# A change to a kernel

A Trainium2 kernel in raw Bass. Each change is traced through the code before it is run; then its result is given, and at the end why.

## The inputs

From the reference program:

~~~python
kernel_name = 'mk_lm_tower_d2_tok_ids256_r4_230e69'
~~~

The reference program's inputs, by name, type and shape:

~~~text
x: int32 [2, 1024]
L0_tok_W: float32 [50257, 64]
L0_attn_Wq: float32 [64, 64]
L0_attn_Wkv: float32 [128, 64]
L0_attn_Wproj: float32 [64, 64]
L0_attn_bproj: float32 [64]
L0_ffn_ln1_w: float32 [64]
L0_ffn_ln2_w: float32 [64]
L0_ffn_wq: float32 [64, 64]
L0_ffn_wk: float32 [32, 64]
L0_ffn_wv: float32 [32, 64]
L0_ffn_wo: float32 [64, 64]
L0_ffn_router_w: float32 [8, 64]
L0_ffn_w1: float32 [8, 170, 64]
L0_ffn_w2: float32 [8, 64, 170]
L0_ffn_w3: float32 [8, 170, 64]
L1_attn_u_w: float32 [192, 64]
L1_attn_u_b: float32 [192]
L1_attn_v_w: float32 [192, 64]
L1_attn_v_b: float32 [192]
L1_attn_o_w: float32 [64, 192]
L1_attn_o_b: float32 [64]
L1_attn_t_w: float32 [64, 64]
L1_attn_t_b: float32 [64]
L1_attn_pos_w: float32 [8, 1]
L1_attn_pos_b: float32 [8]
L1_attn_rpe_lw: float32 [3, 8, 8]
L1_attn_rpe_lb: float32 [3, 8]
L1_attn_out_w: float32 [192, 8]
L1_attn_out_b: float32 [192]
L1_ffn_weight: float32 [64, 64]
L1_ffn_bias: float32 [64]
~~~

## The kernel

This version passes the check below. Parts that the changes do not touch are left out, as marked.

~~~python
from contextlib import ExitStack
import numpy as np
import concourse.bass as bass
from concourse import mybir
F32 = mybir.dt.float32
F32R = mybir.dt.float32r
BF16 = mybir.dt.bfloat16
I32 = mybir.dt.int32
ALU = mybir.AluOpType
ACT = mybir.ActivationFunctionType
AXX = mybir.AxisListType.X
P = 128
B, N, C = 2, 1024, 64
NT = N // P
H1 = 8
NH, NKV, HD = 4, 2, 16
NE, HID = 8, 170
NPAIR = NE // 2
REM = HID - P
D1 = 192
R = 8
LAYERS = 3
L = N // 2
NB = N // L
NW = 3
WINDOW = {(0, 0): 0, (0, 1): 1, (1, 0): 2, (1, 1): 0}
NU = L // 2 // P
NM = L // P
NK = L // P
GR = R + 1
NEG = -1.0e30
TERMS_Q = [0, 0, 0, 1, 1, 2]
TERMS_K = [0, 1, 2, 0, 1, 0]
MROW = 16 * len(TERMS_Q)
KROWS = MROW + 3
TOPK_OFF = float(NE)
ROW_CHUNKS = [(hh, i, c) for hh in range(NH) for i in range(NT) for c in range(i // 4 + 1)]
EARLY = 12
WIDE = len(ROW_CHUNKS) + EARLY
def row_bank(n):
    return n % 6 if n < WIDE else n % 2
def row_free(n):
    return n - 5 if n < WIDE + 2 else n - 1
def col_heads(j):
    return [(hh,) for hh in range(NH)] if j < 4 else [(0, 1), (2, 3)]
COL_STEPS = [(j, heads) for j in range(NT) for heads in col_heads(j)]
def col_steps(b, j):
    return b * len(COL_STEPS) + sum(len(col_heads(i)) for i in range(j + 1))
WCOLS = {}
# ... lines 50 to 56 left out
WTOT = _at
RCOLS = {}
# ... lines 59 to 63 left out
RTOT = _at
ECOLS = {}
# ... lines 66 to 69 left out
ETOT = _at
NSPLIT = ECOLS["rt"][1]
def spread(v, dim, n):
    v = v.unsqueeze(dim)
    shape = list(v.shape)
    shape[dim] = n
    return v.broadcast_to(shape)
def build(nc, idx, emb, pe, wpack, rpack, epack, ident, bfc, rope, tm, tu, tk, scr_q, scr_k, out):
    with ExitStack() as ctx:
        def sb(name, shape, dt=F32):
            return ctx.enter_context(nc.sbuf_tensor(name, shape, dt))
        def sem(name):
            return ctx.enter_context(nc.semaphore(name))
        ps = ctx.enter_context(nc.psum_tensor("ps", [P, 8, 512], F32))
# ... lines 84 to 87 left out
        idt = sb("idt", [P, P])
# ... lines 89 to 93 left out
        xc = sb("xc", [P, NT, B, C])
        sq = sb("sq", [P, NT, B, C])
        x1 = sb("x1", [P, NT, B, C])
        xT = sb("xT", [P, N])
        st = sb("st", [P, 12, NT * B])
        rw = sb("rw", [P, 8, NT * B * NE])
        def W(name, lo=0, hi=None):
            a, b = WCOLS[name]
            return w[:, a + lo:(b if hi is None else a + hi)]
        def RP(name):
            a, b = RCOLS[name]
            return rp[:, a:b]
        def E(name, lo=0, hi=None):
            a, b = ECOLS[name]
            return ew[:, a - NSPLIT + lo:(b if hi is None else a + hi) - NSPLIT]
        def EP(piece, name, lo, hi):
            a = ECOLS[name][0]
            return piece[:, a + lo:a + hi]
        mask_ts, mask_st, ident_b = bfc_s[:, 0:P], bfc_s[:, P:2 * P], bfc_s[:, 2 * P:3 * P]
        def selw(b, pr):
            a = 3 * P + (b * NPAIR + pr) * P
            return bfc_s[:, a:a + P]
# ... lines 116 to 130 left out
        _, _, _, pieces_q, pieces_k, e_raw = plan(arena, ([B * NH, N], BF16), ([B * NKV, N], BF16), ([B, N], F32),
                                                  ([3, N], BF16), ([3, N], BF16), ([NSPLIT], F32))
# ... lines 133 to 137 left out
        us, vs, osp, prd = plan(arena, ([NT, 384], F32), ([NT, 384], F32), ([NB * NK, 2, 384], F32), ([4, 2, 384], F32))
        _, yT3 = plan(arena, ([NT, 384], F32), ([NT, 3, P], F32))
        gt2 = sb("gt2", [P, P])
        af = sb("af", [P, NK, 2, NW, D1])
        afx = sb("afx", [P, 2, NW, D1])
        cbd = sb("cbd", [P, 144])
        tmp = sb("tmp", [P, N])
# ... lines 145 to 149 left out
        with ExitStack() as experts:
            e_hi, e_lo, xs = (experts.enter_context(nc.sbuf_tensor(n, sh, F32R)) for n, sh in (
                ("e_hi", [P, NSPLIT]), ("e_lo", [P, NSPLIT]), ("xs", [P, B, N])))
        share = sb("share", [P, 2 * NSPLIT + B * N])
        pe_s, va1, kf1, qf1, qr, kr_, gt, rh, geo = plan(
            share, ([NT, C], F32), ([NT, 132], F32), ([NT, B, C], F32), ([N], F32), ([N], F32), ([N], F32),
            ([2, L], F32), ([4, 2 * P], F32), ([2, NM, 32], F32))
        kr = kr_[0:64]
        veo, y3, ssum = plan(share, ([2, NB, NU, 384], F32), ([2, 384], F32), ([2 * NB, 2, 384], F32))
        ld_idx, ld_pe, ld_rp, ld_id, ld_w, ld_bf, ld_rope, ld_m, ld_e, ld_u, ld_k = (
            sem(n) for n in ("ld_idx", "ld_pe", "ld_rp", "ld_id", "ld_w", "ld_bf", "ld_rope", "ld_m", "ld_e", "ld_u", "ld_k"))
        gathered = sem("gathered")
        dve_chain, act_chain, pool_chain = sem("dve_chain"), sem("act_chain"), sem("pool_chain")
        names = {}
        def S(name):
            if name not in names:
                names[name] = sem(name)
            return names[name]
        def mm(o, l, r, start=True, stop=True, **kw):
            return nc.tensor.matmul(o, l, r, start=start, stop=stop, **kw)
        block = ctx.enter_context(nc.Block())
        @block.sync
        def _(sp):
# ... lines 173 to 176 left out
            sp.dma_start(w[:], wpack).then_inc(ld_w, 16)
            sp.dma_start(rope_s[:], rope).then_inc(ld_rope, 16)
            sp.dma_start(bfc_s[:], bfc).then_inc(ld_bf, 16)
            sp.wait_ge(gathered, 16 * NT * B)
            for s in range(2):
                sp.dma_start(tm_s[:, s], tm[s]).then_inc(ld_m, 16)
            sp.dma_start(ew[:], epack[:, NSPLIT:ETOT]).then_inc(ld_e, 16)
            sp.wait_ge(S("gf"), 3)
            sp.dma_start(e_raw, epack[:, 0:NSPLIT]).then_inc(ld_e, 16)
            sp.wait_ge(S("k_pieces"), 2)
            sp.dma_start(scr_q.rearrange("s p t -> p s t"), pieces_q).then_inc(S("scr_written"), 16)
            sp.dma_start(scr_k.rearrange("s p t -> p s t"), pieces_k[0:64]).then_inc(S("scr_written"), 16)
            sp.wait_ge(S("scr_written"), 32)
            for n, pc in enumerate(TERMS_Q):
                sp.dma_start(qst[16 * n:16 * n + 16], scr_q[pc].rearrange("(g d) t -> d g t", d=HD)).then_inc(S("stacks"), 16)
            for n, pc in enumerate(TERMS_K):
                sp.dma_start(kst[16 * n:16 * n + 16], scr_k[pc].rearrange("(g d) t -> d g t", d=HD)).then_inc(S("stacks"), 16)
            for s in range(2):
                sp.dma_start(tu_s[:, s], tu[s]).then_inc(ld_u, 16)
            for s in range(2):
                sp.dma_start(tk_s[:, s], tk[s]).then_inc(ld_k, 16)
            for b in range(B):
                sp.wait_ge(S("max_pieces"), b + 1)
                for pc in range(3):
                    sp.dma_start(qst[MROW + pc:MROW + pc + 1, b * NH:(b + 1) * NH, :],
# ... lines 202 to 206 left out
        def _(pool):
            def step(ins):
                chain[0] += 1
                ins.then_inc(pool_chain, 1)
                pool.wait_ge(pool_chain, chain[0])
# ... lines 212 to 229 left out
            for t in range(4):
                b, hf = t // 2, t % 2
                for pr in range(NPAIR):
# ... lines 233 to 235 left out
                    if pr == 0:
                        nc.gpsimd.tensor_copy(z, zp_[:, n % 2, :]).then_inc(S("zsum"), 1)
                    else:
                        pool.wait_ge(S("zsum"), n)
                        nc.gpsimd.tensor_tensor(z, z, zp_[:, n % 2, :], ALU.add).then_inc(S("zsum"), 1)
            pool.wait_ge(S("uv_silu"), NT)
            for i in range(NB):
                hi, lo = vs[:, 4 * i:4 * i + 2], vs[:, 4 * i + 2:4 * i + 4]
                nc.gpsimd.tensor_tensor(veo[:, 1, i], hi, lo, ALU.subtract).then_inc(S("odd"), 1)
            for n in range(NB * NK):
                kt, i = n // NB, n % NB
                for o in range(NB):
# ... lines 248 to 259 left out
        def _(pe):
            def transposes(src, banks, ready, value, done):
                pe.wait_ge(ready, value)
                for j in range(NT):
                    ins = nc.tensor.transpose(ps[:, banks + j // 4, (j % 4) * P:(j % 4 + 1) * P],
                                              src[:, j].rearrange("p b c -> p (b c)"), idt[:])
                    if j % 4 == 3:
                        ins.then_inc(done, 1)
            pe.wait_ge(ld_rp, 16)
            pe.wait_ge(ld_id, 16)
            for i in range(LAYERS + 1):
                pe.wait_ge(S("r_sq"), i + 1)
                mm(ps[:, 0, 0:2 * P], RP("ones"), rh[:, 1]).then_inc(S("r_ss"), 1)
                pe.wait_ge(S("r_act"), i + 1)
                if i < LAYERS:
                    mm(ps[:, 1, 0:2 * P], RP("l%d" % i), rh[:, 3]).then_inc(S("r_lin"), 1)
            nc.tensor.transpose(ps[:, 1, 0:P], rh[:, 3, 0:P], idt[:])
            nc.tensor.transpose(ps[:, 1, P:2 * P], rh[:, 3, P:2 * P], idt[:]).then_inc(S("r_T"), 1)
            transposes(sq, 2, S("n1"), 1, S("T1"))
            pe.wait_ge(ld_w, 16)
            pe.wait_ge(S("xT1"), 2)
            for c in range(2):
                mm(ps[:, 4 + c], W("q1"), xT[:, c * 512:(c + 1) * 512]).then_inc(S("q1"), 1)
            pe.wait_ge(S("geo_done"), 1)
            KVB = (0, 1, 2, 3)
            for j in range(NT):
                mm(ps[:, KVB[j // 2], (j % 2) * 256:(j % 2 + 1) * 256], xT[:, j * P:(j + 1) * P], W("kv1")).then_inc(S("kv1"), 1)
# ... lines 287 to 301 left out
                ins = mm(ps[:, j // 4, (j % 4) * P:(j % 4 + 1) * P], xT[:, j * P:(j + 1) * P], W("proj1"))
            ins.then_inc(S("o1"), 1)
            pe.wait_ge(ld_m, 32)
            pe.wait_ge(S("geo_done"), 1)
            pe.wait_ge(S("xT1b"), 2)
            for s in range(2):
                for q in range(NM):
                    ins = mm(ps[32 * q:32 * q + 32, 4 + s], geo[:, s, q, :], tm_s[:, s, q, :], tile_position=(0, 32 * q))
                ins.then_inc(S("gf"), 1)
            for q in range(NM):
                a = RCOLS["alt"][0] + 2 * q
                ins = mm(ps[32 * q:32 * q + 32, 6, 0:2], geo[:, 0, q, :], rp[:, a:a + 2], tile_position=(0, 32 * q))
            ins.then_inc(S("gf"), 1)
            pe.wait_ge(S("gt_done"), 4)
            transposes(sq, 2, S("n2"), 1, S("T2"))
            pe.wait_ge(S("xT2"), 2)
            for name, bank, rows in (("q2", 4, P), ("q2r", 6, P), ("k2", 0, 64), ("k2r", 2, 64)):
                for c in range(2):
                    ins = mm(ps[0:rows, bank + c], W(name), xT[:, c * 512:(c + 1) * 512])
                ins.then_inc(S("qk2"), 1)
            pe.wait_ge(S("qrot"), 1)
            for j in range(NT):
                ins = mm(ps[:, 4, j * 64:(j + 1) * 64], xT[:, j * P:(j + 1) * P], W("v2"))
            ins.then_inc(S("v2"), 1)
            pe.wait_ge(S("krot"), 1)
            for n in range(2 * NK + 1):
                lhs = gt2[:] if n == 2 * NK else gt[:, 1 - n % 2, n // 2 * P:(n // 2 + 1) * P]
                banks = (0, 2, 6)[n % 3]
                if n >= 3:
                    pe.wait_ge(S("af_done"), n - 2)
                for x in range(2):
                    ins = mm(ps[:, banks + x, 0:288], lhs, RP("outw")[:, x * 288:(x + 1) * 288])
                ins.then_inc(S("afp"), 1)
            pe.wait_ge(S("stacks"), 12 * 16)
            pe.wait_ge(S("k_ones"), 1)
            pe.wait_ge(S("af_done"), 2 * NK + 2)
            pe.wait_ge(ld_bf, 16)
            def score_rows(b, n):
# ... lines 340 to 381 left out
            def y_transposes(b, bank):
                pe.wait_ge(S("yT%d" % b), 2)
                for j in range(NT):
                    ins = nc.tensor.transpose(ps[:, bank + j // 4, (j % 4) * P:(j % 4 + 1) * P], yT[:, b, j * P:(j + 1) * P], idt[:])
                ins.then_inc(S("yTT"), 1)
# ... lines 387 to 485 left out
            pe.wait_ge(S("xT3"), 4)
            def uv(n):
                tile = n % NT
                at = (tile // 4) * L + (1 - tile // 2 % 2) * (L // 2) + tile % 2 * P
                bank = 4 + n % 4 if n < NT else tile
                mm(ps[:, bank, 0:384], xT[:, at:at + P], W(("v3", "u3")[n // NT])).then_inc(S("uv"), 1)
            for n in range(NT):
                if n >= 4:
                    pe.wait_ge(S("uv_read"), n - 3)
                uv(n)
            pe.wait_ge(ld_u, 32)
            pe.wait_ge(S("even"), NB)
            pe.wait_ge(S("odd"), NB)
            pe.wait_ge(S("T3_read"), 1)
            for n in range(NB * NK):
                kt, i = n // NB, n % NB
                if n >= 4:
                    pe.wait_ge(S("spec_read"), n - 3)
                for s in range(2):
                    for u in range(NU):
                        ins = mm(ps[:, 2 * (n % 4) + s, 0:384], tu_s[:, s, u, kt * P:(kt + 1) * P], veo[:, s, i, u, :],
                                 start=(u == 0), stop=(u == NU - 1))
                ins.then_inc(S("spec"), 1)
            for n in range(NT, 2 * NT):
                pe.wait_ge(S("spec_read"), NB * NK - 3 + (n - NT) // 2)
                uv(n)
            pe.wait_ge(ld_k, 32)
            pe.wait_ge(S("uv_read"), 2 * NT)
            def back_transposes(unit):
                for k in range(2):
                    n = 2 * unit + k
                    pe.wait_ge(S("y3"), n + 1)
                    if n >= 2:
                        pe.wait_ge(S("yT3"), n - 1)
                    for c in range(3):
                        ins = nc.tensor.transpose(ps[:, n % 2, c * P:(c + 1) * P],
                                                  y3[:, n % 2, c * P:(c + 1) * P], idt[:])
                    ins.then_inc(S("yTp"), 1)
            def output_projection(blk):
                pe.wait_ge(S("yT3"), 2 * NU * (blk + 1))
                for jj in range(4):
                    n = 2 * (2 * blk + jj - 2) if jj >= 2 else 2 * (2 * blk + 1 - jj) + 1
                    for c in range(3):
                        ins = mm(ps[:, 2 + blk, jj * P:(jj + 1) * P], yT3[:, n, c, :], W("o3", c * P, (c + 1) * P),
                                 start=(c == 0), stop=(c == 2))
                ins.then_inc(S("o3"), 1)
# ... lines 532 to 558 left out
        def _(act):
            chain = [0]
            def step(ins):
                chain[0] += 1
                ins.then_inc(act_chain, 1)
                act.wait_ge(act_chain, chain[0])
            def evac(bank, done_wait, value, out_sem, scale=None):
                act.wait_ge(done_wait, value)
                if scale is None:
                    nc.scalar.copy(xT[:, 0:512], ps[:, bank]).then_inc(out_sem, 1)
                else:
                    nc.scalar.activation(xT[:, 0:512], ps[:, bank], ACT.Copy, scale=scale).then_inc(out_sem, 1)
            loads = [0]
            def next_function(func):
                nc.scalar.activation(unused[:, loads[0]:loads[0] + 1], idt[0:1, 0:1], func).then_inc(S("tables"), 1)
                loads[0] += 1
            act.wait_ge(ld_id, 16)
            next_function(ACT.Sqrt)
            act.wait_ge(ld_rp, 16)
            nc.scalar.activation(rh[:, 0], RP("lag"), ACT.Identity, scale=RP("pw"), bias=RP("pb")).then_inc(S("r_h"), 1)
            for i in range(LAYERS + 1):
                act.wait_ge(S("r_ss"), i + 1)
                if i >= 1:
                    act.wait_ge(S("r_act"), i)
                nc.scalar.activation(rh[:, 2], ps[:, 0, 0:2 * P], ACT.Sqrt, scale=1.0 / R).then_inc(S("r_rms"), 1)
                if i < LAYERS:
                    act.wait_ge(S("r_lin"), i + 1)
                    nc.scalar.activation(rh[:, 0], ps[:, 1, 0:2 * P], ACT.Identity, bias=RP("b%d" % i)).then_inc(S("r_h"), 1)
            act.wait_ge(S("var1"), 1)
            nc.scalar.activation(st[:, 3], st[:, 2], ACT.Sqrt).then_inc(S("std1"), 1)
            next_function(ACT.Exp)
            evac(2, S("T1"), 1, S("xT1"))
            act.wait_ge(S("qmin"), 1)
            nc.scalar.activation(qf1[:], tmp[:], ACT.Exp).then_inc(S("qexp"), 1)
            act.wait_ge(S("kmin"), 1)
            nc.scalar.activation(kf1[:], kf1[:], ACT.Exp).then_inc(S("kexp"), 1)
# ... lines 595 to 599 left out
            for s in range(2):
                act.wait_ge(S("gf"), s + 1)
                nc.scalar.copy(gt[:, s], ps[:, 4 + s]).then_inc(S("gt_done"), 1)
            nc.scalar.copy(gt2[:, 1:P], ps[:, 4, 1:P]).then_inc(S("gt_done"), 1)
            act.wait_ge(S("gf"), 3)
            nc.scalar.copy(gt2[:, 0:1], ps[:, 6, 0:1]).then_inc(S("gt_done"), 1)
            act.wait_ge(S("var2"), 1)
            nc.scalar.activation(st[:, 3], st[:, 2], ACT.Sqrt).then_inc(S("std2"), 1)
            act.wait_ge(S("msq2"), 1)
            nc.scalar.activation(st[:, 6], st[:, 5], ACT.Sqrt).then_inc(S("rms2"), 1)
            next_function(ACT.Exp)
            evac(2, S("T2"), 1, S("xT2"), scale=W("ln1"))
            act.wait_ge(S("v2"), 1)
            act.wait_ge(S("va2_ones"), 1)
            nc.scalar.copy(va2[:, :, :, :, 0:HD],
                           ps[:, 4].rearrange("p (j b k d) -> p j b k d", j=NT, b=B, k=NKV)).then_inc(S("va2"), 1)
            for n in range(2 * NK + 1):
                act.wait_ge(S("afp"), n + 1)
                dst = afx[:, 1] if n == 2 * NK else af[:, n // 2, n % 2]
                banks = (0, 2, 6)[n % 3]
                nc.scalar.copy(dst.rearrange("p d c -> p (d c)").rearrange("p (x c) -> p x c", x=2),
                               ps[:, banks:banks + 2, 0:288]).then_inc(S("af_done"), 1)
            act.wait_ge(S("af_done"), 1)
            nc.scalar.copy(afx[:, 0], af[:, 0, 0]).then_inc(S("af_done"), 1)
            for b in range(B):
                for step_n, (j, heads) in enumerate(COL_STEPS):
# ... lines 626 to 672 left out
            def y_columns(n):
                act.wait_ge(S("yTp"), n + 1)
                src = ps[:, n % 2, 0:384].rearrange("p (c t) -> p c t", c=3)
                nc.scalar.copy(yT3[:, n], src[:, :, ::-1] if n % 2 else src).then_inc(S("yT3"), 1)
# ... lines 677 to 702 left out
        def _(dve):
            V = nc.vector
            chain = [0]
            def step(ins):
                chain[0] += 1
                ins.then_inc(dve_chain, 1)
                dve.wait_ge(dve_chain, chain[0])
            def evac(bank, done_wait, value, out_sem, scale=None):
                dve.wait_ge(done_wait, value)
                if scale is None:
                    V.tensor_copy(xT[:, 512:N], ps[:, bank]).then_inc(out_sem, 1)
                else:
                    V.tensor_scalar(xT[:, 512:N], ps[:, bank], scale, None, ALU.mult).then_inc(out_sem, 1)
            def per_token(v):
                return spread(v, 2, C)
            def flat3(t):
                return t[:].rearrange("p j b c -> p (j b) c")
            def flat2(t):
                return t[:].rearrange("p j b c -> p (j b c)")
            def centre(var_sem):
                step(V.tensor_reduce(st[:, 0], flat3(h), AXX, ALU.add))
                step(V.tensor_scalar(st[:, 0], st[:, 0], 1.0 / C, None, ALU.mult))
                step(V.tensor_tensor(flat3(xc), flat3(h), per_token(st[:, 0]), ALU.subtract))
                step(V.tensor_tensor(flat2(sq), flat2(xc), flat2(xc), ALU.mult))
                step(V.tensor_reduce(st[:, 1], flat3(sq), AXX, ALU.add))
                step(V.tensor_scalar(st[:, 1], st[:, 1], 1.0 / C, None, ALU.mult))
                V.tensor_scalar(st[:, 2], st[:, 1], 1e-5, None, ALU.add).then_inc(var_sem, 1)
            def weigh(n):
                dve.wait_ge(S("wb"), n + 1)
                dve.wait_ge(S("down"), n + 1)
                if n >= 2:
                    dve.wait_ge(S("zsum"), n - 1)
                V.tensor_tensor(zp_[:, n % 2], ps[:, 6], wb[:, n % 2], ALU.mult).then_inc(S("zpair"), 1)
            dve.wait_ge(ld_rp, 16)
            for i in range(LAYERS + 1):
                dve.wait_ge(S("r_h"), i + 1)
                if i >= 1:
                    dve.wait_ge(S("r_ss"), i)
                V.tensor_tensor(rh[:, 1], rh[:, 0], rh[:, 0], ALU.mult).then_inc(S("r_sq"), 1)
                dve.wait_ge(S("r_rms"), i + 1)
                step(V.tensor_scalar(rh[:, 2], rh[:, 2], 1e-8, None, ALU.add))
                step(V.reciprocal(rh[:, 2], rh[:, 2]))
                V.scalar_tensor_tensor(out=rh[:, 3], in0=rh[:, 0], scalar=0.0, in1=rh[:, 2], op0=ALU.max,
                                       op1=ALU.mult).then_inc(S("r_act"), 1)
            dve.wait_ge(S("r_T"), 1)
            dve.wait_ge(S("geo_ones"), 1)
            step(V.tensor_copy(rh[:, 1], ps[:, 1, 0:2 * P]))
            for d in range(NW):
                plus, minus = (rh[:, 1, (2 * d + sd) * 32:(2 * d + sd + 1) * 32].rearrange("p (q r) -> p q r", r=R)
                               for sd in range(2))
                step(V.tensor_tensor(geo[:, 0, :, d * GR:d * GR + R], plus, minus, ALU.add))
                step(V.tensor_tensor(geo[:, 1, :, d * GR:d * GR + R], plus, minus, ALU.subtract))
            dve.wait_ge(gathered, 16 * NT * B)
            dve.wait_ge(ld_pe, 16)
            for b in range(B):
                ins = V.tensor_tensor(h[:, :, b, :], xc[:, :, b, :], pe_s[:], ALU.add)
                step(ins)
            centre(S("var1"))
            dve.wait_ge(S("std1"), 1)
            step(V.reciprocal(st[:, 4], st[:, 3]))
            V.tensor_tensor(flat3(sq), flat3(xc), per_token(st[:, 4]), ALU.mult).then_inc(S("n1"), 1)
            evac(3, S("T1"), 2, S("xT1"))
            dve.wait_ge(S("xT1"), 2)
            V.tensor_copy(st[:, 0], st[:, 4]).then_inc(S("geo_done"), 1)
            dve.wait_ge(S("q1"), 2)
            qps = ps[:, 4:6].rearrange("p a t -> p (a t)")
            V.tensor_scalar(tmp[:], qps, 0.0, None, ALU.min).then_inc(S("qmin"), 1)
            dve.wait_ge(S("kv1"), NT)
            kps = ps[:, 0:4].rearrange("p a (g k c) -> p (a g) k c", g=4, k=2)[:, :, 0, :]
            V.tensor_scalar(kf1.rearrange("p j b c -> p (j b) c"), kps, 0.0, None, ALU.min).then_inc(S("kmin"), 1)
            dve.wait_ge(S("kexp"), 1)
            V.scalar_tensor_tensor(out=kf1.rearrange("p j b c -> p (j b) c"), in0=kps, scalar=0.0, in1=kf1.rearrange("p j b c -> p (j b) c"), op0=ALU.max,
                                   op1=ALU.add).then_inc(S("kf1"), 1)
            dve.wait_ge(S("qexp"), 1)
            V.scalar_tensor_tensor(out=qf1[:], in0=qps, scalar=0.0, in1=qf1[:], op0=ALU.max, op1=ALU.add).then_inc(S("qf1"), 1)
            dve.wait_ge(S("ctx1"), 1)
            dve.wait_ge(ld_w, 16)
# ... lines 780 to 799 left out
            V.tensor_scalar(st[:, 5], st[:, 5], 1e-6, None, ALU.add).then_inc(S("msq2"), 1)
            step(V.tensor_tensor(flat3(x1), flat3(xc), per_token(st[:, 4]), ALU.mult))
            dve.wait_ge(S("rms2"), 1)
            step(V.reciprocal(st[:, 7], st[:, 6]))
            V.tensor_tensor(flat3(sq), flat3(x1), per_token(st[:, 7]), ALU.mult).then_inc(S("n2"), 1)
            evac(3, S("T2"), 2, S("xT2"), scale=W("ln1"))
            dve.wait_ge(ld_rope, 16)
            dve.wait_ge(S("qk2"), 1)
            step(V.tensor_tensor(qr[:], ps[:, 4:6].rearrange("p a t -> p (a t)"), rope_s[:, 0], ALU.mult))
            dve.wait_ge(S("qk2"), 2)
            V.tensor_tensor(tmp[:], ps[:, 6:8].rearrange("p a t -> p (a t)"), rope_s[:, 1], ALU.mult).then_inc(S("qrot"), 1)
            dve.wait_ge(S("qrot"), 1)
            step(V.tensor_tensor(qr[:], qr[:], tmp[:], ALU.add))
            dve.wait_ge(S("qk2"), 4)
            step(V.tensor_tensor(kr[:], ps[0:64, 0:2].rearrange("p a t -> p (a t)"), rope_s[0:64, 0], ALU.mult))
            V.tensor_tensor(tmp[0:64], ps[0:64, 2:4].rearrange("p a t -> p (a t)"), rope_s[0:64, 1], ALU.mult).then_inc(S("krot"), 1)
            dve.wait_ge(S("krot"), 1)
            V.tensor_tensor(kr[:], kr[:], tmp[0:64], ALU.add).then_inc(S("qrot"), 1)
            dve.wait_ge(S("qrot"), 2)
            dve.wait_ge(S("gf"), 3)
            for x, pcs in ((qr, pieces_q), (kr, pieces_k[0:64])):
                t = tmp[:] if x is qr else tmp[0:64]
                step(V.tensor_copy(pcs[:, 0], x[:]))
                step(V.tensor_tensor(t, x[:], pcs[:, 0], ALU.subtract))
                step(V.tensor_copy(pcs[:, 1], t))
                V.tensor_tensor(pcs[:, 2], t, pcs[:, 1], ALU.subtract).then_inc(S("k_pieces"), 1)
            dve.wait_ge(ld_e, 32)
            dve.wait_ge(S("af_done"), 2 * NK + 2)
            V.tensor_copy(e_hi[:], e_raw).then_inc(S("e_split"), 1)
            dve.wait_ge(S("e_split"), 1)
            V.tensor_tensor(e_lo[:], e_raw, e_hi[:].bitcast(F32), ALU.subtract).then_inc(S("e_split"), 1)
            def maxima(b):
                mx = rw[:, b, 0:32]
# ... lines 833 to 943 left out
            dve.wait_ge(S("xT3"), 4)
            V.tensor_copy(st[:, 8], st[:, 4]).then_inc(S("T3_read"), 1)
            def uv_bias(n):
                dve.wait_ge(S("uv"), n + 1)
                bank = 4 + n % 4 if n < NT else n % NT
                dst = (vs if n < NT else us)[:, n % NT]
                V.tensor_tensor(dst, ps[:, bank, 0:384], W("vb" if n < NT else "ub"), ALU.add).then_inc(S("uv_read"), 1)
            for n in range(NT):
                uv_bias(n)
            dve.wait_ge(S("uv_silu"), NT)
            for i in range(NB):
                V.tensor_tensor(veo[:, 0, i], vs[:, 4 * i:4 * i + 2], vs[:, 4 * i + 2:4 * i + 4], ALU.add).then_inc(S("even"), 1)
            def spectra(kt, o):
                q = NB * (NB * kt + 1) + o
                dve.wait_ge(S("part"), 2 * (q + 1))
                V.tensor_tensor(osp[:, o * NK + kt], osp[:, o * NK + kt], ssum[:, (kt % 2) * NB + o],
                                ALU.add).then_inc(S("spectra"), 1)
            dve.wait_ge(S("af_done"), 2 * NK + 2)
            for n in range(NB * NK):
                kt, i = n // NB, n % NB
# ... lines 964 to 974 left out
                dve.wait_ge(S("prd"), NB * (n + 1))
                V.tensor_copy(st[:, 9, 0:1], st[:, 4, 0:1]).then_inc(S("spec_read"), 1)
                if i == 0 and kt >= 1:
                    for o in range(NB):
                        spectra(kt - 1, o)
            for n in range(NT, 2 * NT):
                uv_bias(n)
            for o in range(NB):
                spectra(NK - 1, o)
            step(V.tensor_tensor(flat2(h), flat2(h), flat2(x1), ALU.add))
# ... lines 985 to 1023 left out
def positions():
    pos = np.arange(N, dtype=np.float32)[:, None]
    d = np.arange(C)
    inv = np.power(np.float32(10000.0), -((d - d % 2).astype(np.float32) / np.float32(C))).astype(np.float32)
    ang = (pos * inv).astype(np.float32).astype(np.float64)
    pe = np.where(d % 2 == 0, np.sin(ang), np.cos(ang)).astype(np.float32)
    return np.ascontiguousarray(pe.reshape(NT, P, C).transpose(1, 0, 2))
def rope_tables():
    inv = (1.0 / 10000.0 ** (np.arange(0, HD, 2, dtype=np.float32) / HD)).astype(np.float32)
    f = np.outer(np.arange(N, dtype=np.float32), inv).astype(np.float32)
    emb = np.concatenate([f, f], -1)
    sign = np.where(np.arange(HD) < HD // 2, -1.0, 1.0).astype(np.float32)
    t = np.stack([np.tile(np.cos(emb).T, (P // HD, 1)), np.tile((np.sin(emb) * sign).T, (P // HD, 1))], 1)
    return np.ascontiguousarray(t.astype(np.float32))
# ... lines 1038 to 1053 left out
def kernel(**inputs):
# ... lines 1055 to 1059 left out
    def twice(m):
        k, n = m.shape
        o = np.zeros((2 * k, 2 * n), f32)
        o[:k, :n] = m
        o[k:, n:] = m
        return o
# ... lines 1066 to 1068 left out
    def put(name, m):
        lo, hi = WCOLS[name]
        wp[:m.shape[0], lo:hi] = m.reshape(m.shape[0], -1)
    rows = lambda v, n=1: np.broadcast_to(np.tile(v, n)[None], (P, v.size * n))
# ... lines 1073 to 1094 left out
    put("ln1", np.tile(a["L0_ffn_ln1_w"], 2)[:, None])
# ... lines 1096 to 1098 left out
    put("eidx", np.broadcast_to(np.tile(np.arange(NE) + NE, 16).astype(f32)[None], (P, P)))
    tm, tu, tk, alt = fourier_tables()
    rp = np.zeros((P, RTOT), f32)
    def rput(name, m):
        lo, hi = RCOLS[name]
        rp[:, lo:hi] = m
# ... lines 1105 to 1111 left out
    for i in range(LAYERS):
# ... lines 1113 to 1116 left out
        rput("b%d" % i, np.tile(a["L1_attn_rpe_lb"][i], groups)[:, None])
    rput("pw", np.tile(a["L1_attn_pos_w"][:, 0], groups)[:, None])
    rput("pb", np.tile(a["L1_attn_pos_b"], groups)[:, None])
# ... lines 1120 to 1161 left out
    args = {n: nc.dram_tensor(n, v.shape, mybir.dt.from_np(v.dtype), kind="ExternalInput").ap() for n, v in arrays.items()}
    args["scr_q"] = nc.dram_tensor("scr_q", (3, P, N), BF16, kind="Internal").ap()
    args["scr_k"] = nc.dram_tensor("scr_k", (3, 64, N), BF16, kind="Internal").ap()
    args["out"] = nc.dram_tensor("out", (P, NT * B * C), F32, kind="ExternalOutput").ap()
# ... lines 1166 to 1170 left out
~~~

## The check

Each version is built for the chip and then run in the instruction-level simulator with its race detector on. The run must end, and the outputs must be finite and agree with the reference within bounds. A version can fail by a data race, a semaphore race, a deadlock, NaN or inf, wrong values, a read of memory that it has not written, or a refusal by the build. The simulator fills memory that was never written with NaN and refuses most reads of bytes that still belong to an earlier tile.

## Change 1, to the kernel above

~~~diff
--- before.py
+++ after.py
@@ -27,6 +27,7 @@
 NU = L // 2 // P
 NM = L // P
 NK = L // P
+EARLY_AF = 7
 GR = R + 1
 NEG = -1.0e30
 TERMS_Q = [0, 0, 0, 1, 1, 2]
@@ -183,12 +184,14 @@
             sp.dma_start(ew[:], epack[:, NSPLIT:ETOT]).then_inc(ld_e, 16)
             sp.wait_ge(S("gf"), 3)
             sp.dma_start(e_raw, epack[:, 0:NSPLIT]).then_inc(ld_e, 16)
+            sp.wait_ge(S("k_pieces"), 1)
+            sp.dma_start(scr_q.rearrange("s p t -> p s t"), pieces_q).then_inc(S("scr_q_written"), 16)
             sp.wait_ge(S("k_pieces"), 2)
-            sp.dma_start(scr_q.rearrange("s p t -> p s t"), pieces_q).then_inc(S("scr_written"), 16)
-            sp.dma_start(scr_k.rearrange("s p t -> p s t"), pieces_k[0:64]).then_inc(S("scr_written"), 16)
-            sp.wait_ge(S("scr_written"), 32)
+            sp.dma_start(scr_k.rearrange("s p t -> p s t"), pieces_k[0:64]).then_inc(S("scr_k_written"), 16)
+            sp.wait_ge(S("scr_q_written"), 16)
             for n, pc in enumerate(TERMS_Q):
                 sp.dma_start(qst[16 * n:16 * n + 16], scr_q[pc].rearrange("(g d) t -> d g t", d=HD)).then_inc(S("stacks"), 16)
+            sp.wait_ge(S("scr_k_written"), 16)
             for n, pc in enumerate(TERMS_K):
                 sp.dma_start(kst[16 * n:16 * n + 16], scr_k[pc].rearrange("(g d) t -> d g t", d=HD)).then_inc(S("stacks"), 16)
             for s in range(2):
@@ -239,9 +242,7 @@
                         pool.wait_ge(S("zsum"), n)
                         nc.gpsimd.tensor_tensor(z, z, zp_[:, n % 2, :], ALU.add).then_inc(S("zsum"), 1)
             pool.wait_ge(S("uv_silu"), NT)
-            for i in range(NB):
-                hi, lo = vs[:, 4 * i:4 * i + 2], vs[:, 4 * i + 2:4 * i + 4]
-                nc.gpsimd.tensor_tensor(veo[:, 1, i], hi, lo, ALU.subtract).then_inc(S("odd"), 1)
+            nc.gpsimd.tensor_tensor(veo[:, 1, 1], vs[:, 4:6], vs[:, 6:8], ALU.subtract).then_inc(S("odd"), 1)
             for n in range(NB * NK):
                 kt, i = n // NB, n % NB
                 for o in range(NB):
@@ -270,17 +271,17 @@
             for i in range(LAYERS + 1):
                 pe.wait_ge(S("r_sq"), i + 1)
                 mm(ps[:, 0, 0:2 * P], RP("ones"), rh[:, 1]).then_inc(S("r_ss"), 1)
-                pe.wait_ge(S("r_act"), i + 1)
                 if i < LAYERS:
+                    pe.wait_ge(S("r_act"), i + 1)
                     mm(ps[:, 1, 0:2 * P], RP("l%d" % i), rh[:, 3]).then_inc(S("r_lin"), 1)
-            nc.tensor.transpose(ps[:, 1, 0:P], rh[:, 3, 0:P], idt[:])
-            nc.tensor.transpose(ps[:, 1, P:2 * P], rh[:, 3, P:2 * P], idt[:]).then_inc(S("r_T"), 1)
             transposes(sq, 2, S("n1"), 1, S("T1"))
             pe.wait_ge(ld_w, 16)
             pe.wait_ge(S("xT1"), 2)
             for c in range(2):
                 mm(ps[:, 4 + c], W("q1"), xT[:, c * 512:(c + 1) * 512]).then_inc(S("q1"), 1)
-            pe.wait_ge(S("geo_done"), 1)
+            pe.wait_ge(S("r_act"), LAYERS + 1)
+            nc.tensor.transpose(ps[:, 7, 0:P], rh[:, 3, 0:P], idt[:])
+            nc.tensor.transpose(ps[:, 7, P:2 * P], rh[:, 3, P:2 * P], idt[:]).then_inc(S("r_T"), 1)
             KVB = (0, 1, 2, 3)
             for j in range(NT):
                 mm(ps[:, KVB[j // 2], (j % 2) * 256:(j % 2 + 1) * 256], xT[:, j * P:(j + 1) * P], W("kv1")).then_inc(S("kv1"), 1)
@@ -302,7 +303,7 @@
                 ins = mm(ps[:, j // 4, (j % 4) * P:(j % 4 + 1) * P], xT[:, j * P:(j + 1) * P], W("proj1"))
             ins.then_inc(S("o1"), 1)
             pe.wait_ge(ld_m, 32)
-            pe.wait_ge(S("geo_done"), 1)
+            pe.wait_ge(S("geo_done"), 2 * NW)
             pe.wait_ge(S("xT1b"), 2)
             for s in range(2):
                 for q in range(NM):
@@ -313,6 +314,16 @@
                 ins = mm(ps[32 * q:32 * q + 32, 6, 0:2], geo[:, 0, q, :], rp[:, a:a + 2], tile_position=(0, 32 * q))
             ins.then_inc(S("gf"), 1)
             pe.wait_ge(S("gt_done"), 4)
+            def transfer(n, bank):
+                lhs = gt2[:] if n == 2 * NK else gt[:, 1 - n % 2, n // 2 * P:(n // 2 + 1) * P]
+                for x in range(2):
+                    ins = mm(ps[:, bank + x, 0:288], lhs, RP("outw")[:, x * 288:(x + 1) * 288])
+                ins.then_inc(S("afp"), 1)
+            for n in range(EARLY_AF):
+                if n >= 3:
+                    pe.wait_ge(S("af_done"), n - 2)
+                transfer(n, (2, 6, 4)[n % 3])
+            pe.wait_ge(S("af_done"), EARLY_AF)
             transposes(sq, 2, S("n2"), 1, S("T2"))
             pe.wait_ge(S("xT2"), 2)
             for name, bank, rows in (("q2", 4, P), ("q2r", 6, P), ("k2", 0, 64), ("k2r", 2, 64)):
@@ -324,14 +335,8 @@
                 ins = mm(ps[:, 4, j * 64:(j + 1) * 64], xT[:, j * P:(j + 1) * P], W("v2"))
             ins.then_inc(S("v2"), 1)
             pe.wait_ge(S("krot"), 1)
-            for n in range(2 * NK + 1):
-                lhs = gt2[:] if n == 2 * NK else gt[:, 1 - n % 2, n // 2 * P:(n // 2 + 1) * P]
-                banks = (0, 2, 6)[n % 3]
-                if n >= 3:
-                    pe.wait_ge(S("af_done"), n - 2)
-                for x in range(2):
-                    ins = mm(ps[:, banks + x, 0:288], lhs, RP("outw")[:, x * 288:(x + 1) * 288])
-                ins.then_inc(S("afp"), 1)
+            for n in range(EARLY_AF, 2 * NK + 1):
+                transfer(n, 2 * (n - EARLY_AF))
             pe.wait_ge(S("stacks"), 12 * 16)
             pe.wait_ge(S("k_ones"), 1)
             pe.wait_ge(S("af_done"), 2 * NK + 2)
@@ -489,16 +494,24 @@
                 at = (tile // 4) * L + (1 - tile // 2 % 2) * (L // 2) + tile % 2 * P
                 bank = 4 + n % 4 if n < NT else tile
                 mm(ps[:, bank, 0:384], xT[:, at:at + P], W(("v3", "u3")[n // NT])).then_inc(S("uv"), 1)
-            for n in range(NT):
-                if n >= 4:
+            for n in range(2 * NT):
+                if 4 <= n < NT:
                     pe.wait_ge(S("uv_read"), n - 3)
+                if n == NT:
+                    pe.wait_ge(S("T3_read"), 1)
+                if n >= NT + 4:
+                    pe.wait_ge(S("uv_read"), n - 7)
                 uv(n)
             pe.wait_ge(ld_u, 32)
-            pe.wait_ge(S("even"), NB)
-            pe.wait_ge(S("odd"), NB)
-            pe.wait_ge(S("T3_read"), 1)
             for n in range(NB * NK):
                 kt, i = n // NB, n % NB
+                if n < 4:
+                    pe.wait_ge(S("uv_read"), NT + 2 * n + 2)
+                if n == 0:
+                    pe.wait_ge(S("even"), 2)
+                if n == 1:
+                    pe.wait_ge(S("even"), 3)
+                    pe.wait_ge(S("odd"), 1)
                 if n >= 4:
                     pe.wait_ge(S("spec_read"), n - 3)
                 for s in range(2):
@@ -506,11 +519,8 @@
                         ins = mm(ps[:, 2 * (n % 4) + s, 0:384], tu_s[:, s, u, kt * P:(kt + 1) * P], veo[:, s, i, u, :],
                                  start=(u == 0), stop=(u == NU - 1))
                 ins.then_inc(S("spec"), 1)
-            for n in range(NT, 2 * NT):
-                pe.wait_ge(S("spec_read"), NB * NK - 3 + (n - NT) // 2)
-                uv(n)
             pe.wait_ge(ld_k, 32)
-            pe.wait_ge(S("uv_read"), 2 * NT)
+            pe.wait_ge(S("spec_read"), NB * NK)
             def back_transposes(unit):
                 for k in range(2):
                     n = 2 * unit + k
@@ -576,16 +586,17 @@
             next_function(ACT.Sqrt)
             act.wait_ge(ld_rp, 16)
             nc.scalar.activation(rh[:, 0], RP("lag"), ACT.Identity, scale=RP("pw"), bias=RP("pb")).then_inc(S("r_h"), 1)
-            for i in range(LAYERS + 1):
+            for i in range(LAYERS):
                 act.wait_ge(S("r_ss"), i + 1)
                 if i >= 1:
                     act.wait_ge(S("r_act"), i)
                 nc.scalar.activation(rh[:, 2], ps[:, 0, 0:2 * P], ACT.Sqrt, scale=1.0 / R).then_inc(S("r_rms"), 1)
-                if i < LAYERS:
-                    act.wait_ge(S("r_lin"), i + 1)
-                    nc.scalar.activation(rh[:, 0], ps[:, 1, 0:2 * P], ACT.Identity, bias=RP("b%d" % i)).then_inc(S("r_h"), 1)
+                act.wait_ge(S("r_lin"), i + 1)
+                nc.scalar.activation(rh[:, 0], ps[:, 1, 0:2 * P], ACT.Identity, bias=RP("b%d" % i)).then_inc(S("r_h"), 1)
             act.wait_ge(S("var1"), 1)
             nc.scalar.activation(st[:, 3], st[:, 2], ACT.Sqrt).then_inc(S("std1"), 1)
+            act.wait_ge(S("r_ss"), LAYERS + 1)
+            nc.scalar.activation(rh[:, 2], ps[:, 0, 0:2 * P], ACT.Sqrt, scale=1.0 / R).then_inc(S("r_rms"), 1)
             next_function(ACT.Exp)
             evac(2, S("T1"), 1, S("xT1"))
             act.wait_ge(S("qmin"), 1)
@@ -603,22 +614,36 @@
             nc.scalar.copy(gt2[:, 1:P], ps[:, 4, 1:P]).then_inc(S("gt_done"), 1)
             act.wait_ge(S("gf"), 3)
             nc.scalar.copy(gt2[:, 0:1], ps[:, 6, 0:1]).then_inc(S("gt_done"), 1)
-            act.wait_ge(S("var2"), 1)
-            nc.scalar.activation(st[:, 3], st[:, 2], ACT.Sqrt).then_inc(S("std2"), 1)
-            act.wait_ge(S("msq2"), 1)
-            nc.scalar.activation(st[:, 6], st[:, 5], ACT.Sqrt).then_inc(S("rms2"), 1)
+            def af_copy(n, bank):
+                act.wait_ge(S("afp"), n + 1)
+                dst = afx[:, 1] if n == 2 * NK else af[:, n // 2, n % 2]
+                nc.scalar.copy(dst.rearrange("p d c -> p (d c)").rearrange("p (x c) -> p x c", x=2),
+                               ps[:, bank:bank + 2, 0:288]).then_inc(S("af_done"), 1)
+            for n in range(EARLY_AF):
+                af_copy(n, (2, 6, 4)[n % 3])
+                if n == 2:
+                    act.wait_ge(S("var2"), 1)
+                    nc.scalar.activation(st[:, 3], st[:, 2], ACT.Sqrt).then_inc(S("std2"), 1)
+                if n == 4:
+                    act.wait_ge(S("msq2"), 1)
+                    nc.scalar.activation(st[:, 6], st[:, 5], ACT.Sqrt).then_inc(S("rms2"), 1)
             next_function(ACT.Exp)
             evac(2, S("T2"), 1, S("xT2"), scale=W("ln1"))
+            act.wait_ge(S("gf"), 3)
+            act.wait_ge(S("qrot"), 2)
+            nc.scalar.copy(pieces_q[:, 0], qr[:]).then_inc(S("rounded"), 1)
+            act.wait_ge(S("qrot"), 3)
+            nc.scalar.copy(pieces_k[0:64, 0], kr[:]).then_inc(S("rounded"), 1)
+            act.wait_ge(S("rest"), 1)
+            nc.scalar.copy(pieces_q[:, 1], tmp[:]).then_inc(S("rounded"), 1)
+            act.wait_ge(S("rest"), 2)
+            nc.scalar.copy(pieces_k[0:64, 1], qf1[0:64]).then_inc(S("rounded"), 1)
             act.wait_ge(S("v2"), 1)
             act.wait_ge(S("va2_ones"), 1)
             nc.scalar.copy(va2[:, :, :, :, 0:HD],
                            ps[:, 4].rearrange("p (j b k d) -> p j b k d", j=NT, b=B, k=NKV)).then_inc(S("va2"), 1)
-            for n in range(2 * NK + 1):
-                act.wait_ge(S("afp"), n + 1)
-                dst = afx[:, 1] if n == 2 * NK else af[:, n // 2, n % 2]
-                banks = (0, 2, 6)[n % 3]
-                nc.scalar.copy(dst.rearrange("p d c -> p (d c)").rearrange("p (x c) -> p x c", x=2),
-                               ps[:, banks:banks + 2, 0:288]).then_inc(S("af_done"), 1)
+            for n in range(EARLY_AF, 2 * NK + 1):
+                af_copy(n, 2 * (n - EARLY_AF))
             act.wait_ge(S("af_done"), 1)
             nc.scalar.copy(afx[:, 0], af[:, 0, 0]).then_inc(S("af_done"), 1)
             for b in range(B):
@@ -734,39 +759,46 @@
                     dve.wait_ge(S("zsum"), n - 1)
                 V.tensor_tensor(zp_[:, n % 2], ps[:, 6], wb[:, n % 2], ALU.mult).then_inc(S("zpair"), 1)
             dve.wait_ge(ld_rp, 16)
-            for i in range(LAYERS + 1):
+            def square(i):
                 dve.wait_ge(S("r_h"), i + 1)
                 if i >= 1:
                     dve.wait_ge(S("r_ss"), i)
                 V.tensor_tensor(rh[:, 1], rh[:, 0], rh[:, 0], ALU.mult).then_inc(S("r_sq"), 1)
+            def normalise(i):
                 dve.wait_ge(S("r_rms"), i + 1)
                 step(V.tensor_scalar(rh[:, 2], rh[:, 2], 1e-8, None, ALU.add))
                 step(V.reciprocal(rh[:, 2], rh[:, 2]))
                 V.scalar_tensor_tensor(out=rh[:, 3], in0=rh[:, 0], scalar=0.0, in1=rh[:, 2], op0=ALU.max,
                                        op1=ALU.mult).then_inc(S("r_act"), 1)
+            for i in range(LAYERS):
+                square(i)
+                if i < LAYERS - 1:
+                    normalise(i)
+            dve.wait_ge(gathered, 16 * NT * B)
+            dve.wait_ge(ld_pe, 16)
+            V.tensor_tensor(h[:, :, 0, :], xc[:, :, 0, :], pe_s[:], ALU.add).then_inc(S("embedded"), 1)
+            V.tensor_tensor(h[:, :, 1, :], xc[:, :, 1, :], pe_s[:], ALU.add).then_inc(S("embedded"), 1)
+            normalise(LAYERS - 1)
+            dve.wait_ge(S("embedded"), 2)
+            centre(S("var1"))
+            square(LAYERS)
+            dve.wait_ge(S("std1"), 1)
+            step(V.reciprocal(st[:, 4], st[:, 3]))
+            V.tensor_tensor(flat3(sq), flat3(xc), per_token(st[:, 4]), ALU.mult).then_inc(S("n1"), 1)
+            normalise(LAYERS)
+            evac(3, S("T1"), 2, S("xT1"))
+            dve.wait_ge(S("xT1"), 2)
+            dve.wait_ge(S("q1"), 2)
+            qps = ps[:, 4:6].rearrange("p a t -> p (a t)")
+            V.tensor_scalar(tmp[:], qps, 0.0, None, ALU.min).then_inc(S("qmin"), 1)
             dve.wait_ge(S("r_T"), 1)
             dve.wait_ge(S("geo_ones"), 1)
-            step(V.tensor_copy(rh[:, 1], ps[:, 1, 0:2 * P]))
+            step(V.tensor_copy(rh[:, 1], ps[:, 7, 0:2 * P]))
             for d in range(NW):
                 plus, minus = (rh[:, 1, (2 * d + sd) * 32:(2 * d + sd + 1) * 32].rearrange("p (q r) -> p q r", r=R)
                                for sd in range(2))
-                step(V.tensor_tensor(geo[:, 0, :, d * GR:d * GR + R], plus, minus, ALU.add))
-                step(V.tensor_tensor(geo[:, 1, :, d * GR:d * GR + R], plus, minus, ALU.subtract))
-            dve.wait_ge(gathered, 16 * NT * B)
-            dve.wait_ge(ld_pe, 16)
-            for b in range(B):
-                ins = V.tensor_tensor(h[:, :, b, :], xc[:, :, b, :], pe_s[:], ALU.add)
-                step(ins)
-            centre(S("var1"))
-            dve.wait_ge(S("std1"), 1)
-            step(V.reciprocal(st[:, 4], st[:, 3]))
-            V.tensor_tensor(flat3(sq), flat3(xc), per_token(st[:, 4]), ALU.mult).then_inc(S("n1"), 1)
-            evac(3, S("T1"), 2, S("xT1"))
-            dve.wait_ge(S("xT1"), 2)
-            V.tensor_copy(st[:, 0], st[:, 4]).then_inc(S("geo_done"), 1)
-            dve.wait_ge(S("q1"), 2)
-            qps = ps[:, 4:6].rearrange("p a t -> p (a t)")
-            V.tensor_scalar(tmp[:], qps, 0.0, None, ALU.min).then_inc(S("qmin"), 1)
+                V.tensor_tensor(geo[:, 0, :, d * GR:d * GR + R], plus, minus, ALU.add).then_inc(S("geo_done"), 1)
+                V.tensor_tensor(geo[:, 1, :, d * GR:d * GR + R], plus, minus, ALU.subtract).then_inc(S("geo_done"), 1)
             dve.wait_ge(S("kv1"), NT)
             kps = ps[:, 0:4].rearrange("p a (g k c) -> p (a g) k c", g=4, k=2)[:, :, 0, :]
             V.tensor_scalar(kf1.rearrange("p j b c -> p (j b) c"), kps, 0.0, None, ALU.min).then_inc(S("kmin"), 1)
@@ -809,20 +841,21 @@
             dve.wait_ge(S("qk2"), 2)
             V.tensor_tensor(tmp[:], ps[:, 6:8].rearrange("p a t -> p (a t)"), rope_s[:, 1], ALU.mult).then_inc(S("qrot"), 1)
             dve.wait_ge(S("qrot"), 1)
-            step(V.tensor_tensor(qr[:], qr[:], tmp[:], ALU.add))
+            V.tensor_tensor(qr[:], qr[:], tmp[:], ALU.add).then_inc(S("qrot"), 1)
+            dve.wait_ge(S("qrot"), 2)
             dve.wait_ge(S("qk2"), 4)
             step(V.tensor_tensor(kr[:], ps[0:64, 0:2].rearrange("p a t -> p (a t)"), rope_s[0:64, 0], ALU.mult))
             V.tensor_tensor(tmp[0:64], ps[0:64, 2:4].rearrange("p a t -> p (a t)"), rope_s[0:64, 1], ALU.mult).then_inc(S("krot"), 1)
             dve.wait_ge(S("krot"), 1)
             V.tensor_tensor(kr[:], kr[:], tmp[0:64], ALU.add).then_inc(S("qrot"), 1)
-            dve.wait_ge(S("qrot"), 2)
-            dve.wait_ge(S("gf"), 3)
-            for x, pcs in ((qr, pieces_q), (kr, pieces_k[0:64])):
-                t = tmp[:] if x is qr else tmp[0:64]
-                step(V.tensor_copy(pcs[:, 0], x[:]))
-                step(V.tensor_tensor(t, x[:], pcs[:, 0], ALU.subtract))
-                step(V.tensor_copy(pcs[:, 1], t))
+            dve.wait_ge(S("qrot"), 3)
+            for n, (x, pcs, t) in enumerate(((qr[:], pieces_q, tmp[:]), (kr[:], pieces_k[0:64], qf1[0:64]))):
+                dve.wait_ge(S("rounded"), n + 1)
+                V.tensor_tensor(t, x, pcs[:, 0], ALU.subtract).then_inc(S("rest"), 1)
+            for n, (pcs, t) in enumerate(((pieces_q, tmp[:]), (pieces_k[0:64], qf1[0:64]))):
+                dve.wait_ge(S("rounded"), n + 3)
                 V.tensor_tensor(pcs[:, 2], t, pcs[:, 1], ALU.subtract).then_inc(S("k_pieces"), 1)
+            dve.wait_ge(S("k_pieces"), 2)
             dve.wait_ge(ld_e, 32)
             dve.wait_ge(S("af_done"), 2 * NK + 2)
             V.tensor_copy(e_hi[:], e_raw).then_inc(S("e_split"), 1)
@@ -948,11 +981,12 @@
                 bank = 4 + n % 4 if n < NT else n % NT
                 dst = (vs if n < NT else us)[:, n % NT]
                 V.tensor_tensor(dst, ps[:, bank, 0:384], W("vb" if n < NT else "ub"), ALU.add).then_inc(S("uv_read"), 1)
-            for n in range(NT):
+            for n in range(2 * NT):
                 uv_bias(n)
             dve.wait_ge(S("uv_silu"), NT)
-            for i in range(NB):
-                V.tensor_tensor(veo[:, 0, i], vs[:, 4 * i:4 * i + 2], vs[:, 4 * i + 2:4 * i + 4], ALU.add).then_inc(S("even"), 1)
+            V.tensor_tensor(veo[:, 0, 0], vs[:, 0:2], vs[:, 2:4], ALU.add).then_inc(S("even"), 1)
+            V.tensor_tensor(veo[:, 1, 0], vs[:, 0:2], vs[:, 2:4], ALU.subtract).then_inc(S("even"), 1)
+            V.tensor_tensor(veo[:, 0, 1], vs[:, 4:6], vs[:, 6:8], ALU.add).then_inc(S("even"), 1)
             def spectra(kt, o):
                 q = NB * (NB * kt + 1) + o
                 dve.wait_ge(S("part"), 2 * (q + 1))
@@ -977,8 +1011,6 @@
                 if i == 0 and kt >= 1:
                     for o in range(NB):
                         spectra(kt - 1, o)
-            for n in range(NT, 2 * NT):
-                uv_bias(n)
             for o in range(NB):
                 spectra(NK - 1, o)
             step(V.tensor_tensor(flat2(h), flat2(h), flat2(x1), ALU.add))
~~~

### Trace

1. Diff in order.
- EARLY_AF = 7.
- SP: `scr_written` splits into `scr_q_written` and `scr_k_written`; the scr_q store moves behind `k_pieces` 1.
- Pool: only `veo[:, 1, 1]`, `odd` to 1.
- PE r loop: the last `r_act` wait goes; the two rh[3] transposes move from bank 1 to bank 7, after q1. `geo_done` becomes 6.
- PE: `transfer` 0..6 on bank pairs 2, 6, 4 before T2; 7 and 8 on pairs 0 and 2.
- PE: all 16 `uv` before the spectra, with new waits; `spec_read` 8 replaces `uv_read` 16.
- ACT: last r sqrt after `std1`; seven af copies around the var2 and msq2 roots; four rounding copies (`rounded`).
- DVE: `square`/`normalise` split, `embedded`, geo ops unstepped, rest/rounded exchange with `qf1[0:64]`, all uv_bias first, three veo ops on `even`.

2. SP. `k_pieces` rises only on DVE, for q and then k. Does 1 cover all three q pieces? Pieces 0 and 1 come from ACT (`rounded` 1 and 3). DVE waits `rounded` 3 before writing piece 2, so yes. For k, `rounded` 4 comes before `k_pieces` 2. Each scratch semaphore has one DMA and a wait at the full 16. Twelve `stacks` increments still make 12*16.

3. r chain, LAYERS = 3. PE i=0: `r_sq` 1, bank 0, `r_ss` 1, `r_act` 1, bank 1, `r_lin` 1. At i=2 PE waits `r_act` 3, then `r_lin` 3. At i=3: `r_sq` 4, bank 0, `r_ss` 4, and no further wait. Could ACT's fourth sqrt overwrite rh[2] while normalise(2) reads it, now that `r_act` 3 is not waited there? ACT waits `r_ss` 4, which PE posts after waiting `r_act` 3. Closed. ACT's rh[0] write for r_h 4 waits `r_lin` 3, again after `r_act` 3. square(3) overwrites rh[1] after `r_ss` 3. normalise(3) writes rh[3] after `r_rms` 4, and ACT had waited `r_lin` 3 before that.

4. Can this order deadlock? DVE: square(2), gather, embeds, normalise(2), centre with `var1`, square(3), `std1`, `n1`, normalise(3). ACT: r_rms 3, `r_lin` 3, r_h 4, `var1`, `std1`, `r_ss` 4, r_rms 4, evac. PE: `r_lin` 3, `r_sq` 4, `r_ss` 4, `n1`, T1. Each wait on another engine has its producer earlier in that engine's queue. normalise(2) needs only r_rms 3, and square(3) needs r_h 4, which follows `r_act` 3. No cycle. h is read by centre only after `embedded` 2, which also covers the overwrite of xc.

5. Bank 7 and bank reuse. PE waits `r_act` 4 before its transposes. kv1 then writes banks 0 to 3 with no geo_done wait. Bank 0 was last read by ACT for r_rms 4, before `r_act` 4; bank 1 for r_h 4, also before; banks 2 and 3 were evacuated by `xT1` 2. DVE reads bank 7 while PE writes 0..3: different banks. DVE posts `kmin` and `kf1` later than that stepped copy, so PE work behind `kf1` cannot meet it. rh[1] is overwritten after `r_T`, later on PE than the `r_ss` 4 matmul.

6. geo. After the stepped copy, six ops read rh[1] and write disjoint parts of geo. 2*NW = 6 increments, and PE waits 6. Dropping the steps leaves no read of a pending result. The old copy to st[:, 0] fed nobody in the printed lines: centre writes st[:, 0] anew.

7. Early transfers. gt and gt2 are complete at `gt_done` 4, which also frees banks 4, 5, 6. Pairs: n=0 (2,3), 1 (6,7), 2 (4,5), 3 (2,3) after `af_done` 1, 4 (6,7) after 2, 5 (4,5) after 3, 6 (2,3) after 4. Are banks 2 and 3 still being read from attention 1? Lines 287 to 301 are left out, but PE has waited `xT1b` 2 by then, and the printed o1 goes to banks 0 and 1. DVE reads o1 while ACT reads 2 to 7: no shared bank. PE waits `af_done` 7 before T2 rewrites 2,3; q2 and q2r on 4..7 are covered too.

8. ACT interleave. After copy 2 it waits `var2`, after copy 4 `msq2`. DVE's path to both needs o1 and `std2`, never af. PE transfers 5 and 6 need only af_done 3 and 4. Copies 7 and 8 come from pairs 0 and 2, written after `krot`, when DVE's reads of banks 0..3 are over (the first was stepped). They equal 2*(n-7). Total: 9 copies plus afx[:, 0] = 10 = 2*NK+2.

9. Rounding exchange. `qrot` rises tmp 1, qr 2, kr 3. ACT reads qr at 2, kr at 3. DVE writes tmp[0:64] for krot after `qrot` 2, so the q addition has finished reading tmp. The q rest goes into tmp after `qrot` 3. ACT reads it after `rest` 1, and reads qf1[0:64] after `rest` 2. DVE's final subtractions wait `rounded` 3 and 4, which also imply its own `rest` results. Operands are SBUF on partitions 0..63 or 0..127, an fp32 to bf16 copy, legal on ScalarE. The arena guard: ACT waits `gf` 3 before the first piece write. Is qf1 free? Its PE reads precede `qk2` 4 on a queue whose matmuls, per the Trainium skill's TensorE page, complete in program order.

10. share is reused by e_hi and e_lo, which may cover qf1, qr, kr, gt. e_hi comes after `k_pieces` 2 and `af_done` 10. The first covers ACT's reads and DVE's last read of qf1, the second PE's reads of gt. Cycle? ACT needs `rest` 2, DVE needs `rounded` 2; ACT posts 1 and 2 before waiting `rest`. v2 in bank 4 waits for ACT, and PE writes only 0..3 meanwhile.

11. uv. n=0..3 banks 4..7; n=4..7 wait `uv_read` 1..4; n=8..11 banks 0..3 after `T3_read`; n=12 bank 4 waits 5 (the read of n=4), n=15 waits 8. Correct. Spectra: n=0 banks 0,1 waits `uv_read` 10 (tiles 8, 9); n=1 waits 12; n=2 waits 14 (tiles 12, 13, banks 4,5); n=3 waits 16. n=4 waits `spec_read` 1.

12. veo. `even` 1, 2, 3 are (0,0), (1,0), (0,1); `odd` 1 is (1,1). n=0 reads i=0 and waits 2; n=1 waits 3 and `odd` 1. Signs and slices match the old loops at i=0 and 1. All follow `uv_silu` 8.

13. us is now written before the spectra. Does it meet anything live? us, vs, osp, prd come from one plan call, so they should be disjoint; plan and the ACT silu lines are left out. Earlier arena tenants feed the values behind `xT3`. yT3 lies over vs by the second plan, whose readers finished before spectrum n=1. `spec_read` 8 frees all banks for the back part and follows `uv_read` 16 on DVE. The last spectra were never covered by the old wait either; lines 532 to 558, left out, must wait on `spectra` themselves.

14. No printed line yields a fault. Riskiest is ACT's rounding with qf1 as scratch, closed by `dve.wait_ge(S("k_pieces"), 2)` before e_hi, followed by the early transfers on banks 2,3, closed by `xT1b` 2 and `af_done` 7. Left-out waits on renumbered semaphores remain the residue. The forecast is a pass.

Verdict before the run: it passes the check (chance of passing: 87 in 100).

### Result

The version passed the check.

## Why change 1 passed

A near version failed with a data race:

~~~text
RaceCondition: Single-core race (core 0)
WRITE(e_hi) without proper synchronization with prior op READ(share) which is DVE instruction #72, but this WRITE is only synchronized with DVE instructions through #70.
Prior Instruction I-2290 : DVE TensorTensor wait:S[rounded]>=4 out=[dt.bfloat16@arena_set+21504:[[32768, 64], [1, 1024]]] in=[dt.float32@share_set+2592:[[8208, 64], [1, 1024]], dt.bfloat16@arena_set+20480:[[32768, 64], [1, 1024]]] op=AluOpType.subtract  update:S[k_pieces]++1
Current Instruction I-2293 : DVE TensorCopy wait:S[af_done]>=10 out=[dt.float32r@e_hi_set:[[3080, 128], [1, 3080]]] in=[dt.float32@arena_set+11264:[[16384, 128], [1, 3080]]]  update:S[e_split]++1
~~~

From that version to this one:

~~~diff
--- before.py
+++ after.py
@@ -856,4 +856,5 @@
                 dve.wait_ge(S("rounded"), n + 3)
                 V.tensor_tensor(pcs[:, 2], t, pcs[:, 1], ALU.subtract).then_inc(S("k_pieces"), 1)
+            dve.wait_ge(S("k_pieces"), 2)
             dve.wait_ge(ld_e, 32)
             dve.wait_ge(S("af_done"), 2 * NK + 2)
~~~

The easiest place to break is the new scratch for the k remainder. The new code calls the third piece with `(pieces_k[0:64], qf1[0:64])`, so the last subtraction reads `qf1[0:64]`, which `plan` cuts from `share`. The tensors `e_hi`, `e_lo` and `xs` are closed before `share` is opened, and the message treats `e_hi` and `share` as the same bytes. `V.tensor_copy(e_hi[:], e_raw)` therefore overwrites memory that this subtraction reads.

The near version's message names the pair: I-2290, the subtraction that waits `rounded` >= 4 and increments `k_pieces`, and I-2293, the write of `e_hi` that waits `af_done` >= 10. DVE was synchronized only through its instruction #70, and the read is #72. Neither `ld_e` nor `af_done` stands for that read. The one differing line, `dve.wait_ge(S("k_pieces"), 2)`, waits for both piece subtractions.

The rule comes from the message: program order on DVE does not count as order between a read and a later overwrite; a semaphore wait does.

In the earlier kernel the same subtraction read `tmp[0:64]`, which is a tensor outside `share`, and the reads of `kr` were stepped. No such wait was needed.

On a chip. No chip run of this version is shown, and a pass in the simulator leaves that open.

The trace in hindsight. The forecast was right. Step 10 decided it: it names the overlap of `e_hi` with qf1 and credits `k_pieces` 2 with "DVE's last read of qf1", the very pair in the near version's message. Step 14 names the same line. The recounts hold: 9 + 1 = 10 for `af_done`, 2 * 3 = 6 for `geo_done`, 10, 12, 14 and 16 for `uv_read`, and 2 * 4 = 8 for `spec_read`. Steps 7 and 13 rested partly on left-out lines (attention 1, the reads of o1, the ACT silu, `plan`, and the back part, which "must wait on `spectra`"). The pass settles those doubts for the simulator only.

To carry over. When a change moves a temporary from its own tensor into a region that a later tensor reuses, check that the last read of the temporary is waited for by semaphore (or, on the same engine, by an explicit drain) before the first write of the new tenant, even when both are on the same engine.
